# A change to a kernel

A Trainium2 kernel in raw Bass for eight cores. Each change is traced through the code before it is run; then its result is given, and at the end why.

## The inputs

From the reference program:

~~~python
kernel_name = 'mk_recurrent_d1_jaxref_1024_afed31'
def setup_inputs(seed: int = 0):
    np.random.seed(seed)
    _w = jnp.asarray
    def _L0_attn_setup():
        import jax, jax.numpy as jnp
        import numpy as np
        EMBED_DIM = 1024
        VALUE_DIM = 2048
        NUM_HEADS = 8
        KEY_DIM = EMBED_DIM // NUM_HEADS
        HEAD_DIM = VALUE_DIM // NUM_HEADS
        EPS = 1e-05
        B, S = (2, 2048)
        def _xavier(k, shape, gain):
            a = gain * np.sqrt(6.0 / (shape[0] + shape[1]))
            return jax.random.uniform(k, shape, jnp.float32, -a, a)
        def _rel_pos(slen):
            lin = jnp.linspace(0.0, 1.0, KEY_DIM // 2)
            angle = jnp.repeat(1.0 / 10000.0 ** lin, 2)
            decay = jnp.log1p(-2.0 ** (-5.0 - jnp.arange(NUM_HEADS, dtype=jnp.float32)))
            idx = jnp.arange(slen, dtype=jnp.float32)
            sin = jnp.sin(idx[:, None] * angle[None, :])
            cos = jnp.cos(idx[:, None] * angle[None, :])
            diff = idx[:, None] - idx[None, :]
            m = jnp.where(diff[None] >= 0, jnp.exp(diff[None] * decay[:, None, None]), 0.0)
            m = m / jnp.sqrt(m.sum(-1, keepdims=True))
            return (sin, cos, m)
        def _rotate_every_two(x):
            x1 = x[..., ::2]
            x2 = x[..., 1::2]
            return jnp.stack((-x2, x1), axis=-1).reshape(x.shape)
        key = jax.random.key(seed)
        ks = jax.random.split(key, 6)
        g = 2.0 ** (-2.5)
        return {'x': jax.random.normal(ks[0], (B, S, EMBED_DIM), jnp.float32), 'wq': _xavier(ks[1], (EMBED_DIM, EMBED_DIM), g), 'wk': _xavier(ks[2], (EMBED_DIM, EMBED_DIM), g), 'wv': _xavier(ks[3], (EMBED_DIM, VALUE_DIM), g), 'wg': _xavier(ks[4], (EMBED_DIM, VALUE_DIM), g), 'wo': _xavier(ks[5], (VALUE_DIM, EMBED_DIM), 1.0)}
    _L0_attn_in = _L0_attn_setup()
    def _L0_ffn_setup():
        import jax, jax.numpy as jnp
        import numpy as np
        INT8_MAX = 127.0
        def _absmax_scale(x, axes):
            amax = jnp.max(jnp.abs(x), axis=axes, keepdims=True)
            return jnp.maximum(amax, 1e-12) / INT8_MAX
        key = jax.random.key(seed)
        k1, k2 = jax.random.split(key)
        lhs = jax.random.normal(k1, (4, 8192, 1024), dtype=jnp.float32)
        rhs = jax.random.normal(k2, (1024, 1024), dtype=jnp.float32)
        return {'lhs': lhs, 'rhs': rhs}
    _L0_ffn_in = _L0_ffn_setup()
    _d = {
        "L0_attn_x": _L0_attn_in["x"],
        "L0_attn_wq": _L0_attn_in["wq"],
        "L0_attn_wk": _L0_attn_in["wk"],
        "L0_attn_wv": _L0_attn_in["wv"],
        "L0_attn_wg": _L0_attn_in["wg"],
        "L0_attn_wo": _L0_attn_in["wo"],
        "L0_ffn_rhs": _L0_ffn_in["rhs"],
    }
    _x0 = _d["L0_attn_x"]
    _d["L0_attn_x"] = jax.random.normal(jax.random.fold_in(jax.random.key(seed), 1), (8, 2048, 1024), dtype=_x0.dtype)
    del _x0
    return _d
~~~

## The kernel

This version passes the check below.

~~~python
import numpy as np
import ml_dtypes
import concourse.bass as bass
import concourse.mybir as mybir
from concourse.bass_utils import run_bass_kernel_spmd
F32 = mybir.dt.float32
BF16 = mybir.dt.bfloat16
U8 = mybir.dt.uint8
AF = mybir.ActivationFunctionType
ALU = mybir.AluOpType
AX = mybir.AxisListType
NCORES = 8
S = 2048
D = 1024
H = 8
NT = 16
NC = 8
NU = 32
MAGIC = 12582912.0
EPS = 1e-5
VW = 264
R0 = 5
X0 = R0 + NC
NXF = 6
_TABLES = None
def _host_tables():
    global _TABLES
    if _TABLES is not None:
        return _TABLES
    m_idx = np.arange(64, dtype=np.float64)
    theta = 10000.0 ** (-m_idx / 63.0)
    t_idx = np.arange(S, dtype=np.float64)
    ang = theta[:, None] * t_idx[None, :]
    cos = np.concatenate([np.cos(ang), np.cos(ang)], axis=0)
    sin = np.concatenate([-np.sin(ang), np.sin(ang)], axis=0)
    d_h = 1.0 - 2.0 ** (-5.0 - np.arange(H, dtype=np.float64))
    msum = (1.0 - d_h[:, None] ** (t_idx[None, :] + 1.0)) / (1.0 - d_h[:, None])
    j = np.arange(128, dtype=np.float64)
    i = np.arange(256, dtype=np.float64)
    msk = np.zeros((128, H, 384), dtype=np.float64)
    for h in range(H):
        msk[:, h, 0:256] = np.where(i[None, :] >= j[:, None], d_h[h] ** (-j[:, None]), 0.0)
        msk[:, h, 256:384] = np.where(j[None, :] >= j[:, None], d_h[h] ** (-(128.0 + j[:, None])), 0.0)
    msk *= 128.0 ** -0.5
    btab = (d_h[:, None] ** (1024.0 - t_idx[None, :])) * 128.0 ** -0.5
    arel = d_h[:, None] ** (t_idx[None, :] % 256.0) / np.sqrt(msum)
    wtab = 1.0 / arel ** 2
    def by_tile(a):
        return a.reshape(H, NT, 128).transpose(2, 0, 1).reshape(128, H * NT)
    cols = np.concatenate([by_tile(btab), by_tile(wtab)], axis=1)
    _TABLES = dict(
        cs=np.ascontiguousarray(np.concatenate([cos, sin], axis=1).astype(ml_dtypes.bfloat16)),
        msk=np.ascontiguousarray(msk.reshape(128, H * 384).astype(ml_dtypes.bfloat16)),
        cols=np.ascontiguousarray(cols.astype(np.float32)),
        ident=np.eye(128, dtype=np.float32),
        identb=np.eye(128, dtype=np.float32).astype(ml_dtypes.bfloat16))
    return _TABLES
D_H = [1.0 - 2.0 ** (-5.0 - h) for h in range(H)]
def rhs_block(u):
    return u - R0 if R0 <= u < R0 + NC else None
def x_rows(u):
    return u - X0 if X0 <= u < X0 + NT else None
def transposes_in_order():
    uses = [("x", i) for i in range(4)]
    for u in range(NU):
        if u >= 1:
            uses.append(("k", u - 1))
        if u < 3:
            uses += [("x", 4 * u + 4), ("x", 4 * u + 5), ("x", 4 * u + 6)]
        if u >= 2:
            uses.append(("z", u - 2))
        if u < 3:
            uses.append(("x", 4 * u + 7))
        if rhs_block(u) is not None:
            uses.append(("r", rhs_block(u)))
    uses += [("q", 0), ("k", NU - 1), ("q", 1), ("z", NU - 2), ("q", 2), ("z", NU - 1)]
    uses += [("q", i) for i in range(3, NT)]
    return uses
T_USES = transposes_in_order()
T_AT = {use: n for n, use in enumerate(T_USES)}
T_DVE = {use: sum(1 for k, _ in T_USES[:n + 1] if k == "k") for n, use in enumerate(T_USES)}
T_ACT = {use: n + 1 - T_DVE[use] for n, use in enumerate(T_USES)}
STAGED = [("x", i) for i in range(NT)] + [("r", n) for n in range(NC)] + [("q", i) for i in range(NT)]
def build_nc():
    nc = bass.Bass("TRN2", target_bir_lowering=False)
    d_x = nc.dram_tensor("x_tm", [S, D], F32, kind="ExternalInput").ap()
    d_wqk = nc.dram_tensor("wqk", [H, 128, 2048], F32, kind="ExternalInput").ap()
    d_wvg = nc.dram_tensor("wvg", [H, 128, 4096], F32, kind="ExternalInput").ap()
    d_wo = nc.dram_tensor("wo", [2 * D, D], F32, kind="ExternalInput").ap()
    d_rhsT = nc.dram_tensor("rhsT", [D, D], F32, kind="ExternalInput").ap()
    d_cs = nc.dram_tensor("cs_in", [128, 2 * S], BF16, kind="ExternalInput").ap()
    d_msk = nc.dram_tensor("msk_in", [128, H * 384], BF16, kind="ExternalInput").ap()
    d_cols = nc.dram_tensor("cols_in", [128, 2 * H * NT], F32, kind="ExternalInput").ap()
    d_id = nc.dram_tensor("ident", [128, 128], F32, kind="ExternalInput").ap()
    d_idb = nc.dram_tensor("identb", [128, 128], BF16, kind="ExternalInput").ap()
    d_out = nc.dram_tensor("out", [S, D], F32, kind="ExternalOutput").ap()
    def sb(name, cols, dtype):
        return nc.alloc_sbuf_tensor(name, [128, cols], dtype).ap()
    xn_r = sb("xn_r", 32768, U8)
    zt_r = sb("zt_r", 65536, U8)
    cs_r = sb("cs_r", 8192, U8)
    wt_r = sb("wt_r", 24576, U8)
    qk_r = sb("qk_r", 4096, U8)
    sw_r = sb("sw_r", 4096, U8)
    rq = sb("rq", 8 * 1024, BF16)
    rsb = sb("rsb", 1024, F32)
    msk = sb("msk", H * 384, BF16)
    cols = sb("cols", 2 * H * NT, F32)
    t1 = sb("t1", 1024, BF16)
    qkr = sb("qkr", 2048, BF16)
    kts = sb("kts", 1024, BF16)
    vt = sb("vt", 8 * VW, BF16)
    gs = sb("gs", 2048, BF16)
    scb = sb("scb", 768, BF16)
    zs = sb("zs", 2048, BF16)
    stb = sb("stb", 2 * VW, BF16)
    sqj = sb("sqj", 256, BF16)
    xs = sb("xs", 2048, F32)
    stg = sb("stg", 2048, BF16)
    qt = sb("qt", 2048, BF16)
    dia = sb("dia", 512, F32)
    ones = sb("ones", 128, F32)
    idf = sb("idf", 128, F32)
    idb = sb("idb", 128, BF16)
    bst = sb("bst", 24, F32)
    mv = sb("mv", 32, F32)
    sm = sb("sm", 160, F32)
    ep = sb("ep", 40, F32)
    xnT = xn_r.bitcast(BF16).rearrange("p (g c t) -> p g c t", g=4, c=8)
    wo = xn_r.bitcast(BF16).rearrange("p (c f) -> p c f", c=16)
    x0 = zt_r.bitcast(F32).rearrange("p (i f) -> p i f", i=16)
    zT = zt_r.bitcast(BF16).rearrange("p (c t) -> p c t", c=16)
    cs = cs_r.bitcast(BF16)
    g2 = cs_r.bitcast(BF16).rearrange("p (s f) -> p s f", s=4)
    xf = wt_r.bitcast(F32).rearrange("p (s f) -> p s f", s=NXF)
    wqk = [wt_r[:, 12288 * k:12288 * k + 4096].bitcast(BF16).rearrange("p (c f) -> p c f", c=8)
           for k in range(2)]
    wvg = [wt_r[:, 12288 * k + 4096:12288 * k + 12288].bitcast(BF16).rearrange("p (c f) -> p c f", c=8)
           for k in range(2)]
    qk = qk_r.bitcast(BF16).rearrange("p (s f) -> p s f", s=2)
    sw = sw_r.bitcast(BF16).rearrange("p (s f) -> p s f", s=2)
    fin = qk_r.bitcast(F32).rearrange("p (s f) -> p s f", s=2)
    gt = sw_r.bitcast(F32).rearrange("p (s f) -> p s f", s=2)
    btab = cols[:, 0:H * NT]
    wtab = cols[:, H * NT:2 * H * NT]
    rsd = sm[:, 0:16]
    xmx = sm[:, 16:32]
    xmn = sm[:, 32:48]
    ls = sm[:, 48:64]
    s3 = sm[:, 64:80]
    ms = sm[:, 80:96]
    tm = sm[:, 96:112]
    hlf = sm[:, 112:128]
    rsc = sm[:, 128:136]
    ric = sm[:, 136:144]
    ram = sm[:, 144:145]
    mean = mv.rearrange("p (i s) -> p i s", s=2)[:, :, 0:1]
    ssq = ep[:, 0:8]
    wcl = ep[:, 8:16]
    ycl = ep[:, 16:24]
    fcl = ep[:, 24:32]
    ps_p = [nc.alloc_psum_tensor(f"psP{k}", [128, 512], F32).ap() for k in range(2)]
    ps_o = [nc.alloc_psum_tensor(f"psO{k}", [128, 512], F32).ap() for k in range(3)]
    ps_c = nc.alloc_psum_tensor("psC", [128, 512], F32).ap()
    ps_s = nc.alloc_psum_tensor("psS", [128, 512], F32).ap()
    ps_t = nc.alloc_psum_tensor("psT", [128, 1024], BF16).ap()
    sem = nc.alloc_semaphore
    s_x0 = [sem(f"x0_in{i}") for i in range(NT)]
    s_idb = sem("identity_in")
    s_col = sem("columns_in")
    s_cs = sem("cos_sin_in")
    s_msk = sem("masks_in")
    s_wqk = [sem("wqk_in0"), sem("wqk_in1")]
    s_wvg = [sem("wvg_in0"), sem("wvg_in1")]
    s_swp = [sem("swapped0"), sem("swapped1")]
    s_sin = [sem("side_in0"), sem("side_in1")]
    s_wo = [sem(f"wo_in{k}") for k in range(4)]
    s_xf = [sem(f"xf_in{k}") for k in range(NXF)]
    s_out = [sem("out_even"), sem("out_odd")]
    s_fill = sem("proj_filled")
    s_tF = sem("psT_filled")
    s_cF = sem("scores_filled")
    s_oF = sem("out_filled")
    s_sF = sem("state_filled")
    s_bF = sem("scale_rows_filled")
    s_fF = sem("ffn_filled")
    s_wF = sem("wo_filled")
    s_drn = sem("proj_drained")
    s_tA = sem("psT_emptied_act")
    s_sq = sem("squares")
    s_st = sem("state_copied")
    s_bD = sem("scale_rows_copied")
    s_g2 = sem("gate_done")
    s_v = sem("dve_step")
    s_init = sem("dve_init")
    s_bn = sem("stats_done")
    s_nrm = sem("normalised")
    s_tD = sem("psT_emptied_dve")
    s_cM = sem("scores_masked")
    s_w = sem("floor_done")
    s_z = sem("z_tile")
    s_rope = sem("roped")
    s_side = sem("side_done")
    s_dia = sem("diag_done")
    s_rq = sem("rhs_rounded")
    s_qn = sem("q_rounded")
    s_fD = sem("ffn_drained")
    s_gt = sem("gated")
    s_p = sem("pool_step")
    s_rs = sem("rstd_done")
    s_f = sem("rms_factor")
    s_fot = sem("out_tile")
    def sync(s):
        for i in range(4):
            s.dma_start(out=x0[:, i, :], in_=d_x[128 * i:128 * i + 128, :]).then_inc(s_x0[i], 16)
        s.dma_start(out=cs[:, :], in_=d_cs).then_inc(s_cs, 16)
        for i in range(4, 8):
            s.dma_start(out=x0[:, i, :], in_=d_x[128 * i:128 * i + 128, :]).then_inc(s_x0[i], 16)
        s.dma_start(out=msk[:, :], in_=d_msk).then_inc(s_msk, 16)
        for i in range(8, NT):
            s.dma_start(out=x0[:, i, :], in_=d_x[128 * i:128 * i + 128, :]).then_inc(s_x0[i], 16)
        for u in range(NU):
            p = u % 2
            s.wait_ge(s_drn, 6 * u + 2)
            if u >= 2:
                s.wait_ge(s_rope, u - 1)
            s.dma_start(out=sw[0:64, p, :], in_=qk[64:128, p, :]).then_inc(s_swp[p], 16)
            s.dma_start(out=sw[64:128, p, :], in_=qk[0:64, p, :]).then_inc(s_swp[p], 16)
            n = u + 1 - R0
            if 0 <= n < NC + NT:
                if n >= 2:
                    s.wait_ge(s_side, n - 1)
                src = d_rhsT[128 * n:128 * n + 128, :] if n < NC else \
                    d_x[128 * (n - NC):128 * (n - NC) + 128, :]
                s.dma_start(out=xs[:, 1024 * (n % 2):1024 * (n % 2) + 1024], in_=src
                            ).then_inc(s_sin[n % 2], 16)
            if u == 28:
                s.wait_ge(s_fill, 6 * 28)
                for i in range(3):
                    s.dma_start(out=xf[:, i, :], in_=d_x[128 * i:128 * i + 128, :]).then_inc(s_xf[i], 16)
        s.wait_ge(s_fill, 6 * NU)
        for i in range(3, NXF):
            s.dma_start(out=xf[:, i, :], in_=d_x[128 * i:128 * i + 128, :]).then_inc(s_xf[i], 16)
        for i in range(NT):
            for hf in range(2):
                s.wait_ge(s_fot, 2 * i + hf + 1)
                s.dma_start(out=d_out[128 * i:128 * i + 128, 512 * hf:512 * hf + 512],
                            in_=xf[:, i % NXF, 512 * hf:512 * hf + 512]).then_inc(s_out[i % 2], 16)
            n = i + NXF - 1
            if i >= 1 and n < NT:
                s.wait_ge(s_out[(i - 1) % 2], 32 * ((i - 1) // 2 + 1))
                s.dma_start(out=xf[:, n % NXF, :], in_=d_x[128 * n:128 * n + 128, :]
                            ).then_inc(s_xf[n % NXF], 16)
        s.wait_ge(s_out[0], 32 * (NT // 2))
        s.wait_ge(s_out[1], 32 * (NT // 2))
    def gpsimd(g):
        npl = [0]
        def step(ins):
            npl[0] += 1
            ins.then_inc(s_p, 1)
        def rstd(i):
            g.wait_ge(s_bn, i + 1)
            step(g.tensor_scalar(rsd[:, i:i + 1], mv[:, 2 * i + 1:2 * i + 2], EPS, None, ALU.add))
            g.wait_ge(s_p, npl[0])
            g.tensor_tensor(rsd[:, i:i + 1], rsd[:, i:i + 1], hlf[:, 0:1], ALU.pow).then_inc(s_rs, 1)
        def factor(n):
            c = (2 * n) % 8
            g.wait_ge(s_w, 2 * n + 2)
            step(g.tensor_tensor(ycl[:, c:c + 2], wcl[:, c:c + 2], ssq[:, c:c + 2], ALU.add))
            g.wait_ge(s_p, npl[0])
            g.tensor_tensor(fcl[:, c:c + 2], ycl[:, c:c + 2], hlf[:, 0:2], ALU.pow).then_inc(s_f, 1)
        g.dma_start(out=wqk[0], in_=d_wqk[0].rearrange("p (c f) -> p c f", c=8)).then_inc(s_wqk[0], 16)
        g.dma_start(out=wvg[0], in_=d_wvg[0].rearrange("p (c f) -> p c f", c=8)).then_inc(s_wvg[0], 16)
        g.wait_ge(s_init, 1)
        for i in range(4):
            rstd(i)
        for u in range(NU + 1):
            if u % 4 == 0 and u < 28:
                h = u // 4 + 1
                if h >= 2:
                    g.wait_ge(s_fill, 6 * u)
                p = h % 2
                g.dma_start(out=wqk[p], in_=d_wqk[h].rearrange("p (c f) -> p c f", c=8)
                            ).then_inc(s_wqk[p], 16)
                g.dma_start(out=wvg[p], in_=d_wvg[h].rearrange("p (c f) -> p c f", c=8)
                            ).then_inc(s_wvg[p], 16)
            if u >= 29:
                k = u - 29
                g.wait_ge(s_fill, 6 * u)
                g.dma_start(out=wo[:, 4 * k:4 * k + 4, :],
                            in_=d_wo[512 * k:512 * k + 512, :].rearrange("(c p) f -> p c f", p=128)
                            ).then_inc(s_wo[k], 16)
            if u >= 1:
                factor(2 * u - 2)
            if u < 3:
                for i in range(4 * u + 4, 4 * u + 8):
                    rstd(i)
            if u >= 1:
                factor(2 * u - 1)
        for i in range(NT):
            for hf in range(2):
                g.wait_ge(s_gt, 2 * i + hf + 1)
                xh = xf[:, i % NXF, 512 * hf:512 * hf + 512]
                g.tensor_add(xh, gt[:, hf, :], xh).then_inc(s_fot, 1)
    def vector(v):
        nv = [0]
        def step(ins):
            nv[0] += 1
            ins.then_inc(s_v, 1)
        def staging_free(kind, i):
            n = STAGED.index((kind, i))
            if n >= 2:
                v.wait_ge(s_tF, T_AT[STAGED[n - 2]] + 1)
            return stg[:, 1024 * (n % 2):1024 * (n % 2) + 1024]
        def stats(i):
            b = bst[:, 12 * (i % 2):12 * (i % 2) + 12]
            v.wait_ge(s_x0[i], 16)
            v.bn_stats(b[:, 0:6], x0[:, i, 0:512])
            step(v.bn_stats(b[:, 6:12], x0[:, i, 512:1024]))
            v.wait_ge(s_v, nv[0])
            v.bn_aggr(mv[:, 2 * i:2 * i + 2], b).then_inc(s_bn, 1)
        def normalise(i):
            dst = staging_free("x", i)
            v.wait_ge(s_rs, i + 1)
            v.tensor_scalar(dst, x0[:, i, :], mv[:, 2 * i:2 * i + 1], rsd[:, i:i + 1],
                            ALU.subtract, ALU.mult).then_inc(s_nrm, 1)
        def x_group(tg):
            for i in range(4 * tg, 4 * tg + 4):
                stats(i)
                if i > 4 * tg:
                    normalise(i - 1)
            normalise(4 * tg + 3)
        def mask(n):
            h = n // 8
            v.wait_ge(s_cF, n + 1)
            v.tensor_tensor(scb[:, 384 * (n % 2):384 * (n % 2) + 384], ps_c[:, 0:384],
                            msk[:, 384 * h:384 * h + 384], ALU.mult).then_inc(s_cM, 1)
        def keys(a):
            p = a % 2
            v.wait_ge(s_tF, T_AT[("k", a)] + 1)
            v.tensor_tensor(kts[:, 512 * p:512 * p + 512].rearrange("p (i f) -> p i f", i=4),
                            ps_t[:, 0:512].rearrange("p (i f) -> p i f", i=4),
                            btab[:, 4 * a:4 * a + 4].unsqueeze(2).to_broadcast([128, 4, 128]),
                            ALU.mult).then_inc(s_tD, 1)
        def floor(t):
            v.wait_ge(s_sq, t + 1)
            sc = ps_o[t % 3][:, 256:257]
            v.scalar_tensor_tensor(wcl[:, t % 8:t % 8 + 1], sc, sc, wtab[:, t:t + 1],
                                   ALU.mult, ALU.max).then_inc(s_w, 1)
        def ztile(t):
            a, i = t // 4, t % 4
            p = a % 2
            v.wait_ge(s_f, t // 2 + 1)
            if i == 0 and a >= 2:
                v.wait_ge(s_tF, T_AT[("z", a - 2)] + 1)
            v.scalar_tensor_tensor(zs[:, 1024 * p + 256 * i:1024 * p + 256 * i + 256],
                                   ps_o[t % 3][:, 0:256], fcl[:, t % 8:t % 8 + 1],
                                   gs[:, 1024 * p + 256 * i:1024 * p + 256 * i + 256],
                                   ALU.mult, ALU.mult).then_inc(s_z, 1)
        def cs_of(u, k):
            o = S * k + 512 * (u % 4)
            return cs[:, o:o + 512].unsqueeze(1).to_broadcast([128, 2, 512])
        def rope_cos(u):
            v.wait_ge(s_drn, 6 * u + 2)
            step(v.tensor_tensor(t1.rearrange("p (b t) -> p b t", b=2),
                                 qk[:, u % 2, :].rearrange("p (b t) -> p b t", b=2),
                                 cs_of(u, 0), ALU.mult))
        def rope_sin(u):
            p = u % 2
            v.wait_ge(s_swp[p], 32 * (u // 2 + 1))
            swt = sw[:, p, :].rearrange("p (b t) -> p b t", b=2)
            step(v.tensor_tensor(swt, swt, cs_of(u, 1), ALU.mult))
            v.wait_ge(s_v, nv[0])
            v.tensor_tensor(qkr[:, 1024 * p:1024 * p + 1024], t1, sw[:, p, :],
                            ALU.add).then_inc(s_rope, 1)
        def side(u):
            n = u - R0
            if not 0 <= n < NC + NT:
                return
            xt = xs[:, 1024 * (n % 2):1024 * (n % 2) + 1024]
            v.wait_ge(s_sin[n % 2], 16 * (n // 2 + 1))
            if n >= NC:
                i = n - NC
                v.reduce_max(xmx[:, i:i + 1], xt, axis=AX.X)
                v.tensor_reduce(xmn[:, i:i + 1], xt, axis=AX.X, op=ALU.min).then_inc(s_side, 1)
                return
            step(v.reduce_max(ram, xt, axis=AX.X, apply_absolute_value=True))
            v.wait_ge(s_v, nv[0])
            step(v.tensor_scalar(rsc[:, n:n + 1], ram, 1e-12, 1.0 / 127.0, ALU.max, ALU.mult))
            v.wait_ge(s_v, nv[0])
            step(v.reciprocal(ric[:, n:n + 1], rsc[:, n:n + 1]))
            v.wait_ge(s_v, nv[0])
            step(v.tensor_scalar(xt, xt, ric[:, n:n + 1], None, ALU.mult))
            dst = staging_free("r", n)
            v.wait_ge(s_v, nv[0])
            step(v.tensor_scalar(dst, xt, MAGIC, MAGIC, ALU.add, ALU.subtract))
            v.wait_ge(s_v, nv[0])
            v.tensor_copy(ram, rsc[:, n:n + 1]).then_inc(s_side, 1)
        def diagonals(g):
            if g:
                v.wait_ge(s_bF, g)
            v.wait_ge(s_v, nv[0])
            for k in range(4):
                ins = v.tensor_scalar(dia[:, 128 * k:128 * k + 128], idf,
                                      rsc[:, 4 * g + k:4 * g + k + 1], None, ALU.mult)
            ins.then_inc(s_dia, 1)
        def row_scales():
            def c3(a):
                return a.rearrange("p (i s) -> p i s", s=1)
            v.wait_ge(s_side, NC + NT)
            v.tensor_tensor(c3(tm), c3(xmx), mean, ALU.subtract)
            step(v.tensor_tensor(c3(xmn), mean, c3(xmn), ALU.subtract))
            v.wait_ge(s_v, nv[0])
            step(v.tensor_tensor(tm, tm, xmn, ALU.max))
            v.wait_ge(s_v, nv[0])
            step(v.tensor_tensor(tm, tm, rsd, ALU.mult))
            v.wait_ge(s_v, nv[0])
            step(v.tensor_scalar(ls, tm, 1e-12, 1.0 / 127.0, ALU.max, ALU.mult))
            v.wait_ge(s_v, nv[0])
            step(v.reciprocal(tm, ls))
            v.wait_ge(s_v, nv[0])
            step(v.tensor_tensor(s3, tm, rsd, ALU.mult))
            v.wait_ge(s_v, nv[0])
            step(v.tensor_tensor(c3(ms), c3(s3), mean, ALU.mult))
        def quantise(i):
            v.wait_ge(s_xf[i % NXF], 16 * (i // NXF + 1))
            v.wait_ge(s_v, nv[0])
            if i:
                v.wait_ge(s_qn, i)
            step(v.tensor_scalar(xs[:, 0:1024], xf[:, i % NXF, :], s3[:, i:i + 1], ms[:, i:i + 1],
                                 ALU.mult, ALU.subtract))
            dst = staging_free("q", i)
            v.wait_ge(s_v, nv[0])
            v.tensor_scalar(dst, xs[:, 0:1024], MAGIC, MAGIC, ALU.add, ALU.subtract).then_inc(s_qn, 1)
        def ffn_drain(i):
            for hf in range(2):
                v.wait_ge(s_fF, 2 * i + hf + 1)
                if i:
                    v.wait_ge(s_g2, 2 * (i - 1) + hf + 1)
                v.tensor_tensor(fin[:, hf, :], ps_p[hf][:, 0:512], rsb[:, 512 * hf:512 * hf + 512],
                                ALU.mult).then_inc(s_fD, 1)
        v.memset(hlf, -0.5)
        v.memset(ones, 1.0)
        v.memset(vt, 0.0).then_inc(s_init, 1)
        for i in range(8):
            if i == 0:
                v.wait_ge(s_init, 1)
            ins = v.memset(vt[:, VW * i + 256:VW * i + 257], 1.0)
        ins.then_inc(s_init, 1)
        x_group(0)
        v.wait_ge(s_col, 32)
        for u in range(NU + 1):
            a = u - 1
            if u == 1:
                v.wait_ge(s_msk, 16)
            if a >= 0:
                mask(2 * a)
                keys(a)
                floor(4 * a)
                floor(4 * a + 1)
            if u == 0:
                v.wait_ge(s_cs, 16)
            if u < NU:
                rope_cos(u)
            if u == NU:
                v.wait_ge(s_bD, 2)
                ffn_drain(0)
            if a >= 0:
                ztile(4 * a)
                ztile(4 * a + 1)
                mask(2 * a + 1)
            if u < 3:
                x_group(u + 1)
            if u < NU:
                rope_sin(u)
            if u == NU:
                ffn_drain(1)
            if a >= 0:
                floor(4 * a + 2)
                floor(4 * a + 3)
            side(u)
            if u == R0 + NC:
                diagonals(0)
            if u == R0 + NC + 1:
                diagonals(1)
            if u == X0 + NT:
                row_scales()
            if u == NU - 2:
                quantise(0)
            if u == NU - 1:
                quantise(1)
            if u == NU:
                quantise(2)
            if a >= 0:
                ztile(4 * a + 2)
                ztile(4 * a + 3)
        ffn_drain(2)
        quantise(3)
        for i in range(NT):
            for hf in range(2):
                n = 2 * i + hf
                v.wait_ge(s_wF, n + 1)
                v.wait_ge(s_g2, n + 1)
                if i:
                    v.wait_ge(s_fot, 2 * (i - 1) + hf + 1)
                v.tensor_tensor(gt[:, hf, :], ps_o[n % 3][:, 0:512],
                                g2[:, i % 4, 512 * hf:512 * hf + 512], ALU.mult).then_inc(s_gt, 1)
            if i + 3 < NT:
                ffn_drain(i + 3)
            if i + 4 < NT:
                quantise(i + 4)
    def scalar(s):
        s.dma_start(out=idb, in_=d_idb).then_inc(s_idb, 16)
        s.dma_start(out=cols, in_=d_cols).then_inc(s_col, 16)
        s.dma_start(out=idf, in_=d_id).then_inc(s_col, 16)
        def empty_psT(use, dst, src):
            s.wait_ge(s_tF, T_AT[use] + 1)
            s.copy(dst, src).then_inc(s_tA, 1)
        def blocks(n):
            return ps_t[:, 0:1024].rearrange("p (c t) -> p c t", c=n)
        def x_tile(i):
            empty_psT(("x", i), xnT[:, i // 4, :, 128 * (i % 4):128 * (i % 4) + 128], blocks(8))
        def z_unit(a):
            h, tg = a // 4, a % 4
            s.wait_ge(s_tF, T_AT[("z", a)] + 1)
            s.activation(zT[:, 2 * h:2 * h + 2, 512 * tg:512 * tg + 512], blocks(2), AF.Copy,
                         scale=EPS ** -0.5).then_inc(s_tA, 1)
        def q_tile(i):
            if i >= 2:
                s.wait_ge(s_fF, 2 * (i - 2) + 2)
            empty_psT(("q", i), qt[:, 1024 * (i % 2):1024 * (i % 2) + 1024], ps_t[:, 0:1024])
        def half(u, b):
            s.wait_ge(s_fill, 6 * u + b + 1)
            if b == 0 and u >= 2:
                s.wait_ge(s_rope, u - 1)
            s.copy(qk[:, u % 2, 512 * b:512 * b + 512], ps_p[b][:, 0:512]).then_inc(s_drn, 1)
        def value_gate(u, k):
            p = u % 2
            b = ps_p[k % 2]
            s.wait_ge(s_fill, 6 * u + 2 + k + 1)
            if u >= 2:
                s.wait_ge(s_z, 4 * (u - 2) + k + 1)
            s.copy(vt[:, VW * (4 * p + k):VW * (4 * p + k) + 256], b[:, 0:256])
            s.activation(gs[:, 1024 * p + 256 * k:1024 * p + 256 * k + 256], b[:, 256:512], AF.Silu
                         ).then_inc(s_drn, 1)
        def squares(t):
            s.wait_ge(s_oF, t + 1)
            if t:
                s.wait_ge(s_sq, t)
            s.activation(sqj, ps_o[t % 3][:, 0:256], AF.Square, scale=1.0 / (16.0 * EPS ** 0.5),
                         accum_out=ssq[:, t % 8:t % 8 + 1]).then_inc(s_sq, 1)
        def state(n):
            h, c = n // 8, n % 8
            if c == 7:
                return
            m = 7 * h + c
            s.wait_ge(s_sF, m + 1)
            s.activation(stb[:, VW * (m % 2):VW * (m % 2) + 257], ps_s[:, 0:257], AF.Copy,
                         scale=float(D_H[h] ** (256.0 * (c + 1) - 1024.0))).then_inc(s_st, 1)
        def silu(i):
            for hf in range(2):
                s.wait_ge(s_fD, 2 * i + hf + 1)
                if i >= 4:
                    s.wait_ge(s_gt, 2 * (i - 4) + hf + 1)
                s.activation(g2[:, i % 4, 512 * hf:512 * hf + 512], fin[:, hf, :], AF.Silu,
                             scale=ls[:, i:i + 1]).then_inc(s_g2, 1)
        for i in range(4):
            x_tile(i)
        s.wait_ge(s_init, 2)
        for u in range(NU):
            a = u - 1
            half(u, 0)
            half(u, 1)
            if a >= 0:
                squares(4 * a)
                squares(4 * a + 1)
                state(2 * a)
            value_gate(u, 0)
            if R0 + NC + 1 <= u < R0 + NC + 3:
                g = u - (R0 + NC + 1)
                s.wait_ge(s_bF, g + 1)
                s.copy(rsb[:, 512 * g:512 * g + 512], ps_c[:, 0:512]).then_inc(s_bD, 1)
            if u < 3:
                x_tile(4 * u + 4)
            value_gate(u, 1)
            if u < 3:
                x_tile(4 * u + 5)
            if a >= 0:
                squares(4 * a + 2)
                squares(4 * a + 3)
                state(2 * a + 1)
            value_gate(u, 2)
            if u < 3:
                x_tile(4 * u + 6)
            if u >= 2:
                z_unit(u - 2)
            value_gate(u, 3)
            if u < 3:
                x_tile(4 * u + 7)
            n = rhs_block(u)
            if n is not None:
                empty_psT(("r", n), rq.rearrange("p (c f) -> p c f", c=8)[:, :, 128 * n:128 * n + 128],
                          blocks(8))
        a = NU - 1
        q_tile(0)
        squares(4 * a)
        squares(4 * a + 1)
        state(2 * a)
        q_tile(1)
        silu(0)
        squares(4 * a + 2)
        squares(4 * a + 3)
        z_unit(NU - 2)
        silu(1)
        q_tile(2)
        z_unit(NU - 1)
        silu(2)
        for i in range(3, NT):
            q_tile(i)
            silu(i)
    def tensor(t):
        nT = [0]
        def claim_psT(use):
            n = nT[0]
            assert T_USES[n] == use, (n, use, T_USES[n])
            if n:
                last = T_USES[n - 1]
                if last[0] == "k":
                    t.wait_ge(s_tD, T_DVE[last])
                else:
                    t.wait_ge(s_tA, T_ACT[last])
            nT[0] += 1
        def transpose_blocks(use, srcs):
            claim_psT(use)
            for j, src in enumerate(srcs):
                ins = t.transpose(ps_t[:, 128 * j:128 * j + 128], src, idb)
            ins.then_inc(s_tF, 1)
        def staged(kind, i):
            n = STAGED.index((kind, i))
            b = stg[:, 1024 * (n % 2):1024 * (n % 2) + 1024]
            transpose_blocks((kind, i), [b[:, 128 * c:128 * c + 128] for c in range(NC)])
        def x_tile(i):
            t.wait_ge(s_nrm, i + 1)
            staged("x", i)
        def z_unit(a):
            p = a % 2
            t.wait_ge(s_z, 4 * a + 4)
            transpose_blocks(("z", a), [zs[:, 1024 * p + 256 * i + 128 * c:1024 * p + 256 * i + 128 * c + 128]
                                        for c in range(2) for i in range(4)])
        def fill(u, k):
            h, tg = u // 4, u % 4
            n = 6 * u + k
            b = ps_p[k % 2]
            if n >= 2:
                t.wait_ge(s_drn, n - 1)
            if tg == 0 and k == 0:
                t.wait_ge(s_wqk[h % 2], 16 * (h // 2 + 1))
            if tg == 0 and k == 2:
                t.wait_ge(s_wvg[h % 2], 16 * (h // 2 + 1))
            if h == 0 and k == 0:
                t.wait_ge(s_tA, T_ACT[("x", 4 * tg + 3)])
            for c in range(NC):
                if k < 2:
                    ins = t.matmul(b[:, 0:512], wqk[h % 2][:, c, 128 * k:128 * k + 128],
                                   xnT[:, tg, c, :], start=(c == 0), stop=(c == NC - 1))
                else:
                    ins = t.matmul(b[:, 0:512], xnT[:, tg, c, 128 * (k - 2):128 * (k - 2) + 128],
                                   wvg[h % 2][:, c, :], start=(c == 0), stop=(c == NC - 1))
            ins.then_inc(s_fill, 1)
        def scores(a, c):
            n = 2 * a + c
            q = qkr[:, 1024 * (a % 2):1024 * (a % 2) + 512]
            k = qkr[:, 1024 * (a % 2) + 512:1024 * (a % 2) + 1024]
            if n:
                t.wait_ge(s_cM, n)
            if c == 0:
                t.wait_ge(s_rope, a + 1)
            t.matmul(ps_c[:, 0:256], k[:, 256 * c:256 * c + 128], q[:, 256 * c:256 * c + 256],
                     start=True, stop=True)
            t.matmul(ps_c[:, 256:384], k[:, 256 * c + 128:256 * c + 256],
                     q[:, 256 * c + 128:256 * c + 256], start=True, stop=True).then_inc(s_cF, 1)
        def keys(a):
            o = 1024 * (a % 2) + 512
            transpose_blocks(("k", a), [qkr[:, o + 128 * i:o + 128 * i + 128] for i in range(4)])
        def outputs(a, c):
            h, tg = a // 4, a % 4
            n = 2 * a + c
            cc = 2 * tg + c
            p = a % 2
            sc = scb[:, 384 * (n % 2):384 * (n % 2) + 384]
            if c == 0:
                t.wait_ge(s_drn, 6 * a + 6)
            if cc:
                t.wait_ge(s_st, 7 * h + cc)
            for i in range(2):
                m = 4 * a + 2 * c + i
                o = ps_o[m % 3][:, 0:257]
                if m >= 3:
                    t.wait_ge(s_z, m - 2)
                if cc:
                    sl = VW * ((7 * h + cc - 1) % 2)
                    t.matmul(o, qkr[:, 1024 * p + 256 * c + 128 * i:1024 * p + 256 * c + 128 * i + 128],
                             stb[:, sl:sl + 257], start=True, stop=False)
                if i == 0:
                    t.wait_ge(s_cM, n + 1)
                for j in range(i + 1):
                    vo = VW * (4 * p + 2 * c + j)
                    so = 128 * i if j == 0 else 256
                    ins = t.matmul(o, sc[:, so:so + 128], vt[:, vo:vo + 257],
                                   start=(cc == 0 and j == 0), stop=(j == i))
                ins.then_inc(s_oF, 1)
        def state(a, c):
            h, tg = a // 4, a % 4
            cc = 2 * tg + c
            p = a % 2
            if cc == 7:
                return
            if 7 * h + cc:
                t.wait_ge(s_st, 7 * h + cc)
            if c == 0:
                t.wait_ge(s_tD, T_DVE[("k", a)])
            for j in range(2):
                ko = 512 * p + 128 * (2 * c + j)
                vo = VW * (4 * p + 2 * c + j)
                ins = t.matmul(ps_s[:, 0:257], kts[:, ko:ko + 128], vt[:, vo:vo + 257],
                               start=(cc == 0 and j == 0), stop=(cc == 6 and j == 1),
                               skip_group_check=True)
            ins.then_inc(s_sF, 1)
        def scale_rows(g):
            t.wait_ge(s_dia, g + 1)
            t.wait_ge(s_cM, 2 * (R0 + NC + 1 + g) - 1)
            for k in range(4):
                ins = t.matmul(ps_c[:, 128 * k:128 * k + 128], ones, dia[:, 128 * k:128 * k + 128],
                               start=True, stop=True)
            ins.then_inc(s_bF, 1)
        def ffn(i, hf):
            if hf == 0:
                t.wait_ge(s_tA, T_ACT[("q", i)])
            if i:
                t.wait_ge(s_fD, 2 * (i - 1) + hf + 1)
            for c in range(NC):
                ins = t.matmul(ps_p[hf][:, 0:512], qt[:, 1024 * (i % 2) + 128 * c:1024 * (i % 2) + 128 * c + 128],
                               rq[:, 1024 * c + 512 * hf:1024 * c + 512 * hf + 512],
                               start=(c == 0), stop=(c == NC - 1))
            ins.then_inc(s_fF, 1)
        def q_tile(i):
            t.wait_ge(s_qn, i + 1)
            staged("q", i)
        t.wait_ge(s_idb, 16)
        for i in range(4):
            x_tile(i)
        for u in range(NU):
            a = u - 1
            fill(u, 0)
            if a >= 0:
                scores(a, 0)
                keys(a)
            fill(u, 1)
            if a >= 0:
                outputs(a, 0)
                state(a, 0)
            fill(u, 2)
            if R0 + NC + 1 <= u < R0 + NC + 3:
                scale_rows(u - (R0 + NC + 1))
                t.wait_ge(s_bD, u - (R0 + NC + 1) + 1)
            if a >= 0:
                scores(a, 1)
            if u < 3:
                x_tile(4 * u + 4)
            fill(u, 3)
            if u < 3:
                x_tile(4 * u + 5)
            if a >= 0:
                outputs(a, 1)
                state(a, 1)
            fill(u, 4)
            if u < 3:
                x_tile(4 * u + 6)
            if u >= 2:
                z_unit(u - 2)
            fill(u, 5)
            if u < 3:
                x_tile(4 * u + 7)
            n = rhs_block(u)
            if n is not None:
                t.wait_ge(s_side, n + 1)
                staged("r", n)
        a = NU - 1
        q_tile(0)
        t.wait_ge(s_drn, 6 * NU)
        ffn(0, 0)
        scores(a, 0)
        keys(a)
        ffn(0, 1)
        outputs(a, 0)
        state(a, 0)
        q_tile(1)
        ffn(1, 0)
        scores(a, 1)
        ffn(1, 1)
        outputs(a, 1)
        z_unit(NU - 2)
        q_tile(2)
        ffn(2, 0)
        ffn(2, 1)
        z_unit(NU - 1)
        for k in range(4):
            t.wait_ge(s_wo[k], 16)
        t.wait_ge(s_tA, T_ACT[("z", NU - 1)])
        for i in range(NT):
            for hf in range(2):
                n = 2 * i + hf
                if n >= 3:
                    t.wait_ge(s_gt, n - 2)
                for c in range(16):
                    ins = t.matmul(ps_o[n % 3][:, 0:512], zT[:, c, 128 * i:128 * i + 128],
                                   wo[:, c, 512 * hf:512 * hf + 512],
                                   start=(c == 0), stop=(c == 15))
                ins.then_inc(s_wF, 1)
            if i + 3 < NT:
                q_tile(i + 3)
                ffn(i + 3, 0)
                ffn(i + 3, 1)
    with nc.Block() as block:
        block.sync(sync)
        block.gpsimd(gpsimd)
        block.vector(vector)
        block.scalar(scalar)
        block.tensor(tensor)
    return nc
_NC_CACHE = None
def kernel(L0_attn_x, L0_attn_wq, L0_attn_wk, L0_attn_wv, L0_attn_wg,
           L0_attn_wo, L0_ffn_rhs):
    global _NC_CACHE
    tabs = _host_tables()
    if _NC_CACHE is None:
        _NC_CACHE = build_nc()
    nc = _NC_CACHE
    x = np.asarray(L0_attn_x, dtype=np.float32)
    wo = np.ascontiguousarray(np.asarray(L0_attn_wo, dtype=np.float32))
    rhsT = np.ascontiguousarray(np.asarray(L0_ffn_rhs, dtype=np.float32).T)
    def halves(w):
        w = np.asarray(w, dtype=np.float32).reshape(NC, 128, H, 64, 2)
        return w.transpose(2, 1, 0, 4, 3).reshape(H, 128, NC, 128)
    def wide(w):
        return np.asarray(w, dtype=np.float32).reshape(NC, 128, H, 256).transpose(2, 1, 0, 3)
    wqk = np.ascontiguousarray(np.concatenate([halves(L0_attn_wq), halves(L0_attn_wk)], axis=3)
                               ).reshape(H, 128, 2048)
    wvg = np.ascontiguousarray(np.concatenate([wide(L0_attn_wv), wide(L0_attn_wg)], axis=3)
                               ).reshape(H, 128, 4096)
    in_maps = []
    for c in range(NCORES):
        in_maps.append(dict(x_tm=np.ascontiguousarray(x[c]), wqk=wqk, wvg=wvg, wo=wo, rhsT=rhsT,
                            cs_in=tabs["cs"], msk_in=tabs["msk"], cols_in=tabs["cols"],
                            ident=tabs["ident"], identb=tabs["identb"]))
    res = run_bass_kernel_spmd(nc, in_maps, core_ids=list(range(NCORES)))
    return np.stack([res.results[c]["out"] for c in range(NCORES)])
~~~

## The check

Each version is built for the chip and then run in the instruction-level simulator with its race detector on. The run must end, and the outputs must be finite and agree with the reference within bounds. A version can fail by a data race, a semaphore race, a deadlock, NaN or inf, wrong values, a read of memory that it has not written, or a refusal by the build. The simulator fills memory that was never written with NaN and refuses most reads of bytes that still belong to an earlier tile.

## Change 1, to the kernel above

~~~diff
--- before.py
+++ after.py
@@ -71,10 +71,10 @@
             uses.append(("z", u - 2))
         if u < 3:
             uses.append(("x", 4 * u + 7))
-        if rhs_block(u) is not None:
-            uses.append(("r", rhs_block(u)))
-    uses += [("q", 0), ("k", NU - 1), ("q", 1), ("z", NU - 2), ("q", 2), ("z", NU - 1)]
-    uses += [("q", i) for i in range(3, NT)]
+        if rhs_block(u - 1) is not None:
+            uses.append(("r", rhs_block(u - 1)))
+    uses += [("q", 0), ("k", NU - 1), ("q", 1), ("z", NU - 2), ("q", 2), ("q", 3), ("z", NU - 1)]
+    uses += [("q", i) for i in range(4, NT)]
     return uses
 T_USES = transposes_in_order()
 T_AT = {use: n for n, use in enumerate(T_USES)}
@@ -456,6 +456,8 @@
             if a >= 0:
                 mask(2 * a)
                 keys(a)
+                if u == NU:
+                    quantise(2)
                 floor(4 * a)
                 floor(4 * a + 1)
             if u == 0:
@@ -466,9 +468,9 @@
                 v.wait_ge(s_bD, 2)
                 ffn_drain(0)
             if a >= 0:
+                mask(2 * a + 1)
                 ztile(4 * a)
                 ztile(4 * a + 1)
-                mask(2 * a + 1)
             if u < 3:
                 x_group(u + 1)
             if u < NU:
@@ -490,12 +492,11 @@
             if u == NU - 1:
                 quantise(1)
             if u == NU:
-                quantise(2)
+                quantise(3)
             if a >= 0:
                 ztile(4 * a + 2)
                 ztile(4 * a + 3)
         ffn_drain(2)
-        quantise(3)
         for i in range(NT):
             for hf in range(2):
                 n = 2 * i + hf
@@ -597,25 +598,27 @@
             value_gate(u, 3)
             if u < 3:
                 x_tile(4 * u + 7)
-            n = rhs_block(u)
+            n = rhs_block(u - 1)
             if n is not None:
                 empty_psT(("r", n), rq.rearrange("p (c f) -> p c f", c=8)[:, :, 128 * n:128 * n + 128],
                           blocks(8))
         a = NU - 1
         q_tile(0)
+        q_tile(1)
         squares(4 * a)
         squares(4 * a + 1)
         state(2 * a)
-        q_tile(1)
+        z_unit(NU - 2)
         silu(0)
+        q_tile(2)
         squares(4 * a + 2)
         squares(4 * a + 3)
-        z_unit(NU - 2)
         silu(1)
-        q_tile(2)
+        q_tile(3)
+        silu(2)
         z_unit(NU - 1)
-        silu(2)
-        for i in range(3, NT):
+        silu(3)
+        for i in range(4, NT):
             q_tile(i)
             silu(i)
     def tensor(t):
@@ -781,44 +784,48 @@
             fill(u, 5)
             if u < 3:
                 x_tile(4 * u + 7)
-            n = rhs_block(u)
+            n = rhs_block(u - 1)
             if n is not None:
                 t.wait_ge(s_side, n + 1)
                 staged("r", n)
         a = NU - 1
         q_tile(0)
+        scores(a, 0)
+        keys(a)
         t.wait_ge(s_drn, 6 * NU)
         ffn(0, 0)
-        scores(a, 0)
-        keys(a)
+        q_tile(1)
         ffn(0, 1)
         outputs(a, 0)
         state(a, 0)
-        q_tile(1)
+        z_unit(NU - 2)
         ffn(1, 0)
         scores(a, 1)
+        q_tile(2)
         ffn(1, 1)
         outputs(a, 1)
-        z_unit(NU - 2)
-        q_tile(2)
         ffn(2, 0)
+        q_tile(3)
         ffn(2, 1)
-        z_unit(NU - 1)
-        for k in range(4):
-            t.wait_ge(s_wo[k], 16)
-        t.wait_ge(s_tA, T_ACT[("z", NU - 1)])
         for i in range(NT):
+            if i == 12:
+                t.wait_ge(s_tA, T_ACT[("z", NU - 1)])
             for hf in range(2):
                 n = 2 * i + hf
                 if n >= 3:
                     t.wait_ge(s_gt, n - 2)
+                if n == 1:
+                    z_unit(NU - 1)
+                elif hf == 1 and i + 3 < NT:
+                    q_tile(i + 3)
                 for c in range(16):
+                    if n == 0 and c % 4 == 0:
+                        t.wait_ge(s_wo[c // 4], 16)
                     ins = t.matmul(ps_o[n % 3][:, 0:512], zT[:, c, 128 * i:128 * i + 128],
                                    wo[:, c, 512 * hf:512 * hf + 512],
                                    start=(c == 0), stop=(c == 15))
                 ins.then_inc(s_wF, 1)
             if i + 3 < NT:
-                q_tile(i + 3)
                 ffn(i + 3, 0)
                 ffn(i + 3, 1)
     with nc.Block() as block:
~~~

### Trace

1. The hunks, in order.
 - `transposes_in_order`: `r` entries come one unit later. The tail becomes q0, k31, q1, z30, q2, q3, z31, q4 to q15. This sets `T_AT`, `T_ACT`, `T_DVE` (psT).
 - DVE: at u=32 `quantise(2)` moves behind `keys(31)`. `mask(2a+1)` moves ahead of `ztile(4a)`. `quantise(3)` moves ahead of `ztile(126)`.
 - ACT: `r` copies come one unit later, and the tail order changes (q, squares, z, silu).
 - PE: `r` transposes come one unit later and the tail is reordered. The wo loop starts before `z_unit(31)`, waits `s_wo` per four blocks, waits for z31 at i=12, and runs `q_tile(i+3)` inside the loop.

2. Does the PE claim order equal `T_USES`? The PE tail gives q0, `keys(31)`, q1, `z_unit(30)`, q2, q3. In the wo loop, n=1 gives z31, then i=1 with hf=1 gives q4, and i=12 gives q15. At i=0, hf=1 the `n == 1` branch takes the slot, so q3 is not claimed twice. The assert holds. ACT empties q0, q1, z30, q2, q3, z31, q4 onward in that same order, so `s_tA` counts match.

3. The later `r` units: is staging still safe? `rhs_block(u - 1)` gives r0 at u=6 and r7 at u=13. `side(u)` with n=u-5 calls `staging_free("r", n)`, which waits for r(n-2), transposed at PE unit u-1. That transpose needs `s_side` n-1, incremented by DVE in unit u-2. No cycle arises. `quantise(0)` at u=30 waits for r6, transposed in unit 12. `rq` is first read by `ffn(0,0)`, which follows the q0 claim and so every `r` copy.

4. `mask(2a+1)` ahead of `ztile(4a)`: can it hang? The mask waits for `scores(a,1)`, which follows `outputs(a,0)` on PE. That needs `s_z >= m - 2`, at most 4a-1 for m=4a+1, and those ztiles belong to the previous unit. At u=14 `scale_rows(0)` wants `s_cM >= 27`, met by mask(26), and `s_bD` comes from ACT after `value_gate(14,0)`, which needs `s_z` 49. The scb half it overwrites was read by `outputs(a-1,1)`, earlier on PE than `scores(a,1)`; the Trainium skill says matmuls start and complete in program order. This move is sound.

5. The tail, for deadlock.
 - DVE at u=32: mask(62), keys(31), quantise(2), floor 124 and 125, ffn_drain(0), mask(63), ztile 124 and 125, ffn_drain(1), floor 126 and 127, quantise(3), ztile 126 and 127, ffn_drain(2).
 - PE `ffn(0,1)` needs q1 (`s_qn` 2, from u=31) and the k31 emptying, both available.
 - `scores(31,1)` follows `ffn(1,0)`, which needs `s_fD` 1 and the q1 copy; ffn_drain(0) precedes mask(63).
 - `q_tile(2)` needs z30 emptied. ACT reaches z30 after squares 124, 125 and state(62), all fed by `outputs(31,0)` and `state(31,0)`.
 - `outputs(31,1)` needs `s_z` 125, given by ztile(124). ffn_drain(1) needs silu(0), which ACT runs before `q_tile(2)`.
 - `quantise(3)` needs `s_xf[3]`, loaded after `s_fill` 192.
 - `z_unit(31)` needs `s_z` 128 and q3 emptied; ACT's q3 needs `s_fF` 4. Then `quantise(4)` follows ffn_drain(3), and ffn(3) follows n=1 on PE, ahead of q4.
 Every wait is met.

6. zT before z31 is copied: token tile i reads columns 128i to 128i+127 for all c. z31 writes columns 1536 to 2047, used only from i=12, where the `T_ACT[("z", NU - 1)]` wait stands. z30 writes 1024 to 1535, and its copy is awaited by the q2 claim. The first wo pass waits `s_wo[c // 4]` at c=0, 4, 8, 12. Closed.

7. The ps_o banks: who still reads them as the wo loop begins? `outputs` for a=31 uses m=124 to 127, so ps_o[1], ps_o[2], ps_o[0], ps_o[1]. The loop writes `ps_o[n % 3]` with n=0 into ps_o[0], the bank of m=126. The only s_gt wait is `if n >= 3`. Formerly `z_unit(NU - 1)`, with `t.wait_ge(s_z, 4 * a + 4)` = 128, stood ahead of the loop; now it runs at n=1, after n is 0.

8. Readers of ps_o[0] for m=126 are squares(126) on ACT, floor(126) on DVE and ztile(126) on DVE. Is each ordered before matmul n=0?
 - squares(126) increments `s_sq`, floor(126) waits for it, quantise(3) waits on `s_v` and follows the floor in DVE's queue, and `q_tile(3)` waits `s_qn` 4. Those two readers have a path.
 - ztile(126) is issued after `quantise(3)`, so `s_qn` 4 says nothing of it. Its own increment takes `s_z` to 127.

9. Does any other PE wait ahead of n=0 carry it?
 - `s_z`: the highest is 125, in `outputs(31,1)` for m=127.
 - `ffn(2,0)` and `ffn(2,1)` wait `s_fD` 3 and 4, from ffn_drain(1), ahead of ztile(126).
 - The q3 claim waits for the ACT copy of q2, which precedes squares(126).
 - `s_wo[3]` is a DMA issued at Pool's u=32 before its factors, gated by `s_fill` 192.
 None follows ztile(126). Thus the start=True matmul on ps_o[0] and the DVE read of `ps_o[0][:, 0:256]` have nothing between them. The Trainium skill's PSUM page says a TensorE write and a VectorE read of one bank and quadrant at the same time are not arbitrated and collide.

10. The neighbours: n=1 on ps_o[1] (m=127) follows `s_z` 128 in `z_unit(31)`, and n=2 on ps_o[2] (m=125) does too. Only n=0 is exposed. In time, q3's transposes and `ffn(2,1)` sit between quantise(3) and n=0, so ztile(126) may well finish first and give right values, but that is timing and no semaphore.

11. Weighing: shapes and engines are unchanged, the assert passes, and no cycle was found. The missing order in step 9 exists on every schedule, so a race detector should report PE's first wo matmul against DVE's `ztile(126)` on psO0. A data race is forecast.

Verdict before the run: it fails with a data race (chance of passing: 5 in 100).

### Result

The version failed with a data race.

~~~text
PsumBankConflict: PSUM bank conflict (core 0): PE WRITE(psO0) and the earlier DVE READ(psO0) both use PSUM bank 2, partitions 0-31, and nothing orders them: the earlier instruction is DVE instruction #630 and engine PE is only synchronized with DVE instructions through #629.
Prior Instruction I-2029 : DVE TensorScalarPtr out=[dt.bfloat16@zs_set+1536:[[2048, 128], [1, 256]]] in=[dt.float32@psO0_set:[[512, 128], [1, 256]], dt.float32@ep_set+30:[[40, 128], [1, 1]], dt.bfloat16@gs_set+1536:[[2048, 128], [1, 256]]] op0=AluOpType.mult reverse0=False op1=AluOpType.mult reverse1=False apply_transpose=False is_tensor_scalar_addr=False is_scalar_tensor_tensor=True is_tensor_tensor_scan=False negate_second_output=False  update:S[z_tile]++1
Current Instruction I-7311 :  PE Matmult out=[dt.float32@psO0_set:[[512, 128], [1, 512]]] in=[dt.bfloat16@xn_r_set:[[16384, 128], [1, 512]], dt.bfloat16@zt_r_set:[[32768, 128], [1, 128]]] start_tensor_calc=True stop_tensor_calc=False tile_size=(128, 128) tile_position=(0, 0) 
~~~

## Trying a fix

Steps 8 and 9 found this. `zs_set+1536` and `ep_set+30` give i=2, p=1 and column 6 of `fcl`, hence ztile(126), DVE #630. The PE matmul I-7311 is n=0 on psO0. A repair needs `s_z` at 127 before that matmul.

~~~diff
--- before.py
+++ after.py
@@ -808,4 +808,5 @@
         q_tile(3)
         ffn(2, 1)
+        t.wait_ge(s_z, 4 * a + 3)
         for i in range(NT):
             if i == 12:
~~~

Count 127 comes only with ztile(126), so the read of psO0 is over before n=0. Its inputs are squares and floors 126 and 127, factor(63) and quantise(3), all fed by PE work ahead of the wait, so no cycle arises. psO1 and psO2 are covered by count 128 in `z_unit(31)`. The remaining risk is a second race that the first report hid, for instance z31's copy into `zT` beside the early token tiles, whose columns are disjoint. Chance of passing: 92 in 100.

The patched version passed the check.

The run confirms that count 127 of `s_z` ahead of the wo loop removes the conflict and brings no deadlock; the patched version was not run on a chip. The patch cures the fault: it gives up only the overlap of the first wo matmul with `ztile(126)`, and `z_unit(31)` stays at n=1. The same wait could stand inside the loop, for n=0 alone.

## Why change 1 failed

The deciding rule is the one in the message: a TensorE write and an earlier VectorE read that use one PSUM bank and quadrant must be ordered; by the Trainium skill's PSUM page, the two at the same time are not arbitrated, raise a collision and mostly spoil the read. Before the change, the wait inside `z_unit(NU - 1)` stood ahead of the wo loop and ordered every ztile before any wo matmul. A chip would be harmed whenever the two overlap; whether they do in time is not run.

The trace in hindsight. The forecast was right, by the right cause; steps 7 to 9 decided it.

Step 3 holds: STAGED puts r6 two places before q0, and `rhs_block(u - 1)` = 6 gives u=12, so `quantise(0)` at u=30 waits for a transpose of unit 12, long since issued.

Step 5's finding of no deadlock is borne out by the patched version, which runs to the end with the same order of calls and one more wait.

To carry over. When a call is moved past the first write of a reused PSUM bank, list the waits inside it and check whether other waits on that engine cover every earlier reader of the bank, on each engine that reads it; a wait on an instruction queued just ahead of a reader does not cover that reader.
